# A change to a kernel

A Trainium2 kernel in raw Bass. Each change is traced through the code before it is run; then its result is given, and at the end why.

## The inputs

From the reference program:

~~~python
kernel_name = 'mk_recurrent_d1_jaxref_r8_36ad3b'
~~~

The reference program's inputs, by name, type and shape:

~~~text
L0_attn_X: float32 [2, 1024, 256]
L0_attn_S_n: float32 [2, 256]
L0_attn_W_Q: float32 [256, 256]
L0_attn_hh_b: float32 [256]
L0_attn_gn_weight: float32 [256]
L0_attn_gn_bias: float32 [256]
L0_ffn_Wr: float32 [32, 256]
L0_ffn_br: float32 [32]
L0_ffn_W1: float32 [32, 128, 256]
L0_ffn_W2: float32 [32, 256, 128]
L0_ffn_Ws1: float32 [256, 256]
L0_ffn_Ws2: float32 [256, 256]
~~~

## The kernel

This version passes the check below. Parts that the changes do not touch are left out, as marked.

~~~python
import numpy as np
import concourse.bass as bass
from concourse import mybir
from contextlib import ExitStack
ALU = mybir.AluOpType
ACT = mybir.ActivationFunctionType
AX = mybir.AxisListType
PE_ONLY = [mybir.EngineType.PE]
F32 = mybir.dt.float32
F16 = mybir.dt.float16
I32 = mybir.dt.int32
P = 128
B, T, D = 2, 1024, 256
KC = D // P
E, M = 32, 128
SH = 256
NS = SH // M
N = NS + E
G, EG = 8, E // 8
KG, K = 4, 6
NT = B * T // P
J = 4
NCH = NT // J
# ... lines 24 to 28 left out
DENSE = (4, 2, 0, 0)
BLOCKS = [c for c in range(NCH) if DENSE[c]]
dense_tiles = lambda c: range(c * J, c * J + DENSE[c])
routed_tiles = lambda c: range(c * J + DENSE[c], (c + 1) * J)
ROUTED = [j for c in range(NCH) for j in routed_tiles(c)]
NR = len(ROUTED)
ROUTED_CHUNKS = [c for c in range(NCH) if len(routed_tiles(c))]
seeds_of = lambda b: slice(E * sum(DENSE[c] for c in BLOCKS[:b]), E * sum(DENSE[c] for c in BLOCKS[:b + 1]))
experts_in = lambda c: J // DENSE[c]
first_routed = lambda c: sum(len(routed_tiles(i)) for i in range(c))
PAIRS = NT // 2
TILES = (K * P * NR + E * (P - 1)) // P
# ... lines 41 to 50 left out
HRING = 4
YRING = 9
KRING = 3
# ... lines 54 to 61 stand in the diff
SCALE = 2.5
MARK = 4.0
NONE = -1.0
MAGIC = 0x5F3759DF
RBITS = 10
TURNS = (P * NR + (1 << RBITS) - 1) >> RBITS
# ... lines 68 to 73 left out
def units():
    early = [("dense", BLOCKS[0], u) for u in range(NS)]
    early += [("shared", c, u) for c in ROUTED_CHUNKS for u in range(NS)]
    dense = [("dense", BLOCKS[0], u) for u in range(NS, N)]
    dense += [("dense", c, u) for c in BLOCKS[1:] for u in range(0, N, experts_in(c))]
    out = list(early)
# ... lines 80 to 86 stand in the diff
            return ctx.enter_context(nc.sbuf_tensor(name, shape, dt))
        def bank(name, shape, dt=F32):
            return ctx.enter_context(nc.psum_tensor(name, shape, dt))
        def sem(name):
            return ctx.enter_context(nc.semaphore(name))
        xs = sb("xs", [P, NT, D])
        xn16 = sb("xn16", [P, NT, 2, D], F16)
        xh = sb("xh", [P, 2, KC, NT * P], F16)
        wt = sb("wt", [P, N, 2, WCOLS], F16)
        acc = xs
        sm = xn16[:, :, :, :].rearrange("p j h d -> p j (h d)").bitcast(F32)
# ... lines 98 to 100 left out
        yk = stage[:, 0:KRING * K * D].rearrange("p (n k d) -> p n k d", k=K, d=D)
# ... lines 102 to 104 left out
        hd_of = lambda p: sm[:, p // J * 2 * J + p % J:p // J * 2 * J + p % J + J + 1:J, :]
        cst = sb("cst", [P, 3 * P + NR * K + 1 + E])
        ident = cst[:, 0:P]
        iota = cst[:, 2 * P:3 * P]
        code = cst[:, 3 * P:3 * P + NR * K].rearrange("p (i k) -> p i k", k=K)
        no_place = cst[:, 3 * P + NR * K:3 * P + NR * K + 1]
        incl_at = 3 * P + NR * K + 1
        id16 = sb("id16", [P, P], F16)
        tri16 = sb("tri16", [P, P], F16)
        incl16 = sb("incl16", [E, E], F16)
        iota6 = sb("iota6", [P, P, K], F16)
        ones16 = sb("ones16", [P, P], F16)
        wr_sb = sb("wr_sb", [P, KC, E])
        wrhi = sb("wrhi", [P, KC, E], F16)
        wrlo = sb("wrlo", [P, KC, E], F16)
        br_sb = sb("br_sb", [1, E])
        brhi = sb("brhi", [1, E], F16)
        brlo = sb("brlo", [1, E], F16)
        gate_bc = sb("gate_bc", [P, GRING, CH])
        wqhi = sb("wqhi", [P, KC, D], F16)
        wqlo = sb("wqlo", [P, KC, D], F16)
        hbs = sb("hbs", [P, D])
        gn_sb = sb("gn_sb", [P, 4])
# ... lines 128 to 133 stand in the diff
        vare = sb("vare", [P, NT])
        power = sb("power", [P, J])
        gseed = sb("gseed", [P, sum(DENSE) * E])
        gwork = sb("gwork", [P, sum(DENSE) * E])
        shift = sb("shift", [P, NT])
# ... lines 139 to 157 left out
        gate = sb("gate", [P, NT, E])
        tz = sb("tz", [P, 2, D])
        gt = tz[0:E, :, :].rearrange("e j d -> e (j d)")
# ... lines 161 to 177 left out
        wk = sb("wk", [P, NR, K])
# ... lines 179 to 188 left out
        xb = xgt[:, :].bitcast(F32).rearrange("p (j d) -> p j d", d=D)
# ... lines 190 to 199 left out
        flat_g = flat(0)
        prefix = flat(2)
        x_landed = [sem(f"x_landed{c}") for c in range(NCH)]
# ... lines 203 to 212 left out
        yk_landed = [sem(f"yk_landed{s}") for s in range(KRING)]
        x_again = [sem(f"x_again{c}") for c in range(NCH)]
# ... lines 215 to 222 left out
        xlo_ready = sem("xlo_ready")
# ... lines 224 to 232 left out
        gt_ready = sem("gt_ready")
# ... lines 234 to 255 left out
        shared_out = sem("shared_out")
        y_out = sem("y_out")
        y_act = sem("y_act")
        sum_done = sem("sum_done")
# ... lines 260 to 265 stand in the diff
        hd_ready = sem("hd_ready")
        hsq_ready = sem("hsq_ready")
# ... lines 268 to 276 stand in the diff
        dense_at = [k for k, u in enumerate(UNITS) if u[0] == "dense" and u[2] >= NS]
        dense_no = {k: n for n, k in enumerate(dense_at)}
        def width(k):
            kind, i, u = UNITS[k]
            return P * (len(tiles_of(i)) if kind == "slots" else J if kind == "dense" else J - DENSE[i])
        pairs_of = lambda tiles: [tiles[h:h + 2] for h in range(0, len(tiles), 2)]
        leaves = {}
        for k, (kind, i, u) in enumerate(UNITS):
            if kind == "slots":
                leaves[k] = pairs_of(tiles_of(i))
            elif kind == "shared" and u == NS - 1:
                leaves[k] = pairs_of(routed_tiles(i))
        exits = [(k, h) for k in sorted(leaves) for h in range(len(leaves[k]))]
# ... lines 290 to 302 stand in the diff
        VAR_AT = lambda p: Q_AT(p) + 4
        ROOT_AT = lambda h: VAR_AT(HALF * h + HALF - 1) + 1
        NORM_AT = lambda p: ROOT_AT(p // HALF) + NEWTON + p % HALF
        TURN_AT = lambda p: BIAS_AT(PAIRS - 1) + 1 + 2 * p
# ... lines 307 to 328 stand in the diff
            after = finish_at[j] = max(sums_at(j), after + 1)
# ... lines 330 to 338 stand in the diff
        act_relus = lambda k: sum(by_act(i) for i in range(k))
        def wait_relu(engine, k):
            if by_act(k):
                engine.wait_ge(relu_act, act_relus(k + 1))
            else:
                engine.wait_ge(relu_dve, k + 1 - act_relus(k + 1))
        low_by_dve = lambda k: k >= POOL_LOWS
        dve_lows = lambda k: sum(low_by_dve(i) for i in range(k))
        def wait_lo(engine, k):
            if low_by_dve(k):
                engine.wait_ge(lo_dve, dve_lows(k + 1))
            else:
                engine.wait_ge(lo_pool, k + 1 - dve_lows(k + 1))
        def wait_split(engine, s):
            if s < POOL_STEPS:
                engine.wait_ge(wlo_pool, s + 1)
            else:
                engine.wait_ge(wlo_dve, s - POOL_STEPS + 1)
        def wait_y(engine, v):
            if exit_by_act(*slot_exits[v]):
                engine.wait_ge(y_act, y_act_before(v + 1))
            else:
                engine.wait_ge(y_out, v + 1 - y_act_before(v + 1))
        left_at = lambda i: i + (1 if i == LAST else 2)
# ... lines 363 to 368 left out
        def wait_bank(engine, *use):
            n = use_no[use]
            if n < 3:
                engine.wait_ge(shared_out, len(shared_no))
                engine.wait_ge(gt_ready, len(BLOCKS))
            else:
                wait_y(engine, store_no[uses[n - 3]])
        @block.sync
        def _(sp):
# ... lines 378 to 380 left out
            def load_w(s):
                if s >= WRING:
                    wait_split(sp, s - WRING)
                at = s * WSTEP * WCOLS
                sp.dma_start(wst[:, s % WRING, :, :].rearrange("p a w -> p (a w)"), wts[:, at:at + WSTEP * WCOLS])\
                  .then_inc(w_landed[s % WRING], 16)
            def turn_slots(g):
                own = tiles_of(g)
                if g == 0:
                    sp.wait_ge(x_placed, 16 * NR * K)
                    sp.wait_ge(place_ready, 1)
                    sp.wait_ge(wqlo_ready, 1)
                if g >= TRING:
                    sp.wait_ge(l1_done, unit_at[("slots", g - TRING, 0)] + 1)
                sp.dma_start_transpose(xt[:, g % TRING, :, 0:len(own) * P], xtab[own[0] * P:(own[-1] + 1) * P, :])\
                  .then_inc(xt_landed[g % TRING], 16)
            def load_gate(n):
                if n >= GRING:
                    wait_relu(sp, dense_at[n - GRING])
                kind, c, u = UNITS[dense_at[n]]
                w = P * DENSE[c]
                sp.dma_start(gate_bc[:, n % GRING, :].rearrange("p (u w) -> p u w", w=w),
                             gtab[BLOCKS.index(c), u - NS:u - NS + experts_in(c), 0:w].partition_broadcast(P))\
                  .then_inc(g_landed[n % GRING], 16)
            def load_again(c):
# ... lines 406 to 412 stand in the diff
                sp.dma_start(dst, src).then_inc(consts_landed, 16)
            for c in range(1, NCH):
# ... lines 415 to 417 left out
            for dst, src in ((wq_sb[:, :, :], wq), (hbs[:, :], hh_b.partition_broadcast(P)), (gn_sb[:, :], gn),
                             (cos_sb[:, :, :], cos), (sin_sb[:, :, :], sin)):
                sp.dma_start(dst, src).then_inc(branch_landed, 16)
            def store_gates(b):
                sp.wait_ge(gt_ready, b + 1)
                sp.dma_start(gtab[b, :, 0:P * DENSE[BLOCKS[b]]], gt[:, 0:P * DENSE[BLOCKS[b]]]).then_inc(gt_stored, 16)
            sp.wait_ge(zero_ready, 1)
            own_rows = xtab.rearrange("(p n) w -> p (n w)", p=P)
            for n in range(0, TILES, CLEAR):
                sp.dma_start(own_rows[:, n * 2 * D:(n + CLEAR) * 2 * D], zeros).then_inc(x_cleared, 16)
# ... lines 428 to 430 left out
            sp.wait_ge(gt_stored, 16)
# ... lines 432 to 436 left out
            for k in range(EARLY, END + 1):
# ... lines 438 to 441 left out
                if k == GATES_AT + 2:
                    store_gates(1)
                    sp.wait_ge(gt_stored, 16 * len(BLOCKS))
# ... lines 445 to 455 left out
            for s in range(J):
                sp.wait_ge(out_stored[s], 16 * (NT // J))
        @block.gpsimd
        def _(pool):
            def row_rstd(c):
                cols = slice(c * J, (c + 1) * J)
                pool.wait_ge(var_ready, c + 1)
                nc.gpsimd.tensor_tensor(rstd[:, cols], vare[:, cols], power[:, :], ALU.pow).then_inc(root_ready, 1)
            def low_x(c):
                for j in range(c * J, (c + 1) * J):
                    pool.wait_ge(xhi_ready, j + 1)
                    nc.gpsimd.tensor_tensor(xn16[:, j, 1, :], xn[:, j % J, :], xn16[:, j, 0, :], ALU.subtract)\
                      .then_inc(xlo_ready, 1)
# ... lines 469 to 478 left out
            def gate_root(b):
                c = BLOCKS[b]
                pool.wait_ge(gate_ready, b + 1)
                own = gate[:, c * J:c * J + DENSE[c], :].rearrange("p j e -> p (j e)")
# ... lines 483 to 520 left out
            def place_x(i, k):
                nc.gpsimd.indirect_dma_start(xtab, bass.IndirectOffsetOnAxis(slot[:, i, k:k + 1], 0),
                                             xn16[:, ROUTED[i], :, :].rearrange("p h d -> p (h d)"), None)\
                  .then_inc(x_placed, 16)
            def place_y(v):
                own = leaves[slot_exits[v][0]][slot_exits[v][1]]
                wait_y(pool, v)
                for q, a in enumerate(own):
                    nc.gpsimd.indirect_dma_start(ytab, bass.IndirectOffsetOnAxis(place_of[:, a:a + 1], 0),
# ... lines 530 to 546 stand in the diff
            for i in range(NR):
                for k in range(K):
                    place_x(i, k)
            pool.wait_ge(place_ready, 1)
            for v in range(len(slot_exits)):
                place_y(v)
            for s in range(YRING):
                pool.wait_ge(y_stored[s], 16 * sum(len(leaves[k][h]) for k, h in slot_exits[s::YRING]))
# ... lines 555 to 565 stand in the diff
            def normalise(c):
                act.wait_ge(rstd_ready, c + 1)
                for j in range(c * J, (c + 1) * J):
                    if j >= J:
                        act.wait_ge(xlo_ready, j - J + 1)
                    nc.scalar.activation(xn[:, j % J, :], xs[:, j, :], ACT.Identity, scale=rstd[:, j:j + 1],
# ... lines 572 to 575 left out
            def high_x(j):
                act.wait_ge(xn_ready, j + 1)
                nc.scalar.activation(xn16[:, j, 0, :], xn[:, j % J, :], ACT.Copy).then_inc(xhi_ready, 1)
# ... lines 579 to 586 stand in the diff
                    act.wait_ge(picked, c - 1)
                nc.scalar.activation(th[:, c % 2, :, :].rearrange("p j e -> p (j e)"), flat_q[:, 0:J * E], ACT.Tanh,
                                     scale=0.5 / WR_SCALE).then_inc(th_ready, 1)
            def high_w(s):
                act.wait_ge(w_landed[s % WRING], 16 * (s // WRING + 1))
                if s < SCALED:
                    act.wait_ge(w_scaled, s + 1)
                    nc.scalar.activation(wt[:, s * WSTEP:(s + 1) * WSTEP, 0, :], wst[:, s % WRING, :, :], ACT.Copy)\
                      .then_inc(whi_ready, 1)
                elif s < POOL_STEPS:
                    nc.scalar.activation(wst[:, s % WRING, :, :], wst[:, s % WRING, :, :], ACT.Copy, scale=W_SCALE)
                    act.drain()
                    nc.scalar.activation(wt[:, s * WSTEP:(s + 1) * WSTEP, 0, :], wst[:, s % WRING, :, :], ACT.Copy)\
                      .then_inc(whi_ready, 1)
                else:
                    nc.scalar.activation(wt[:, s * WSTEP:(s + 1) * WSTEP, 0, :], wst[:, s % WRING, :, :], ACT.Copy,
                                         scale=W_SCALE).then_inc(whi_ready, 1)
            def copy_gates(b):
                n = DENSE[BLOCKS[b]]
# ... lines 606 to 614 stand in the diff
                    wait_lo(act, k - HP)
                nc.scalar.activation(hf[:, k % HP, 0:width(k)], hp[:, k % HP, 0:width(k)], ACT.Relu).then_inc(relu_act, 1)
            def square(k):
                gated = k in dense_no
                wait_relu(act, k)
                nc.scalar.activation(hf[:, k % HP, 0:width(k)], hf[:, k % HP, 0:width(k)], ACT.Square,
                                     scale=W_SCALE ** (-0.5 if gated else -1.0))
            def high(k):
                act.drain()
                nc.scalar.activation(hhi[:, k % HRING, 0:width(k)], hf[:, k % HP, 0:width(k)], ACT.Copy)\
                  .then_inc(hi_done, 1)
            def leave_shared(k):
                for h, own in enumerate(leaves[k]):
                    act.wait_ge(l2_done, exit_no[k, h] + 1)
                    nc.scalar.activation(acc[:, own[0]:own[-1] + 1, :], rot[:, shared_bank(h), 0:len(own), :], ACT.Copy,
                                         scale=1.0 / W_SCALE).then_inc(shared_out, 1)
            def leave_slots(k, h):
                own, v = leaves[k][h], store_no[k, h]
# ... lines 633 to 635 left out
                nc.scalar.activation(ysb[:, v % YRING, 0:len(own), :], rot[:, bank_of[k, h], 0:len(own), :], ACT.Copy).then_inc(y_act, 1)
            def leave_sum(c):
                for h, own in enumerate(pairs_of(dense_tiles(c))):
# ... lines 639 to 652 stand in the diff
            nc.scalar.activation(brhi[:, :], br_sb[:, :], ACT.Copy, scale=WR_SCALE)
            nc.scalar.activation(wrhi[:, :, :], wr_sb[:, :, :], ACT.Copy, scale=WR_SCALE).then_inc(consts_ready, 1)
            nc.scalar.activation(tri16[:, :], cst[:, P:2 * P], ACT.Copy)
            nc.scalar.activation(incl16[:, :], cst[0:E, incl_at:incl_at + E], ACT.Copy)
            nc.scalar.activation(iota6[:, :, :], iota.unsqueeze(2).broadcast_to([P, P, K]), ACT.Copy).then_inc(consts_ready, 1)
            def early(k):
# ... lines 659 to 670 left out
            early(0)
# ... lines 672 to 674 left out
            early(1)
# ... lines 676 to 678 left out
            for k in range(2, EARLY):
                early(k)
                if k - 2 in leaves:
# ... lines 682 to 685 left out
                if k == 6:
                    act.wait_ge(branch_landed, 16 * 5)
                    nc.scalar.activation(wqhi[:, :, :], wq_sb[:, :, :], ACT.Copy, scale=WQ_SCALE).then_inc(wq_ready, 1)
            for k in range(EARLY, END):
# ... lines 690 to 696 left out
                if k - 2 in leaves and UNITS[k - 2][0] == "shared":
# ... lines 698 to 701 left out
                    for b in range(1, len(BLOCKS)):
                        copy_gates(b)
# ... lines 704 to 709 stand in the diff
                for p in pairs_at(k, MEAN_AT):
                    act.wait_ge(hd_ready, p + 1)
                    nc.scalar.activation(hh[:, :, :], hd_of(p), ACT.Square).then_inc(hsq_ready, 1)
                for p in pairs_at(k, SM_AT):
                    act.wait_ge(st_ready, p + 1)
                    for ch in range(KC):
                        op = nc.scalar.activation(sm[:, p // J * 2 * J + ch * J + p % J, :],
                                                  bp[:, ch, :], ACT.Identity,
                                                  scale=gn_sb[:, ch:ch + 1], bias=gn_sb[:, 2 + ch:3 + ch])
                    op.then_inc(sm_ready, 1)
# ... lines 720 to 725 stand in the diff
        def _(pe):
            def transpose_x(i):
                if i >= 2:
                    pe.wait_ge(xh_ready, i - 1)
                for q in range(2):
                    j = 2 * i + q
                    pe.wait_ge(xlo_ready, j + 1)
                    for half in range(2):
                        for kc in range(KC):
                            mm = nc.tensor.transpose(turned(i % 2)[:, q, half * KC + kc, :],
                                                     xn16[:, j, half, kc * P:(kc + 1) * P], id16[:, :])
                mm.then_inc(xt_ready, 1)
            def router(c):
                pe.wait_ge(xh_ready, 2 * c + 2)
                if c > 0:
# ... lines 741 to 747 stand in the diff
                        nc.tensor.matmul(o, own[:, 0, kc, :], wrlo[:, kc, :], start=False, stop=False)
                        nc.tensor.matmul(o, own[:, 1, kc, :], wrhi[:, kc, :], start=False, stop=False)
                        mm = nc.tensor.matmul(o, own[:, 0, kc, :], wrhi[:, kc, :], start=False, stop=(kc == KC - 1))
                mm.then_inc(logits_ready, 1)
            def turn_gates(b):
                pe.wait_ge(groot_ready, b + 1)
                if b > 0:
                    pe.wait_ge(eoff_ready, 1)
                    pe.wait_ge(gt_ready, b)
                for q in range(DENSE[BLOCKS[b]]):
                    mm = nc.tensor.transpose(flat_g[0:E, q * P:(q + 1) * P], root[:, q, :], ident)
                mm.then_inc(gt_turned, 1)
            def count_before(c):
                n0, n1 = first_routed(c), first_routed(c + 1)
                pe.wait_ge(selm_ready, ROUTED_CHUNKS.index(c) + 1)
# ... lines 763 to 770 left out
            def count():
                pe.wait_ge(th_ready, NCH)
# ... lines 773 to 780 left out
            def experts():
                pe.wait_ge(gt_ready, 1)
# ... lines 783 to 785 left out
            def place(tiles):
                for i in tiles:
                    pe.wait_ge(one_ready, i + 1)
                    for k in range(K):
                        mm = nc.tensor.matmul(flat_q[:, 0:TILES], one_b[:, i % OHRING, :, k], one_a[:, i % OHRING, k, 0:TILES],
                                              start=(i == 0 and k == 0), stop=(i == NR - 1 and k == K - 1),
                                              skip_group_check=True)
                    mm.then_inc(one_used, 1)
            weights = wt[:, :, :, :].rearrange("p n h w -> p (n h w)")
            W2 = D
            LO = WCOLS
            at = {}
            def first(k):
# ... lines 799 to 801 left out
                if kind == "slots":
# ... lines 803 to 806 left out
                    at[k] = nc.values_load_multi_w_load_instructions(
                        eoff[0:1, tiles[0]:tiles[0] + len(tiles)], engines=PE_ONLY, min_val=NS * WOFF,
                        max_val=(N - 1) * WOFF,
                        skip_runtime_bounds_check_because="the vector engine holds it between these")[1]
                    for q, a in enumerate(tiles):
                        pe.wait_ge(xt_landed[i % TRING], 16 * (i // TRING + 1))
                        o = hp[:, k % HP, q * P:(q + 1) * P]
                        for kc in range(KC):
                            hi = weights[:, bass.ds(at[k][q] + kc * M, M)]
                            lo = weights[:, bass.ds(at[k][q] + (LO + kc * M), M)]
                            nc.tensor.matmul(o, hi, xt[:, i % TRING, kc, q * P:(q + 1) * P], start=(kc == 0), stop=False)
                            nc.tensor.matmul(o, hi, xt[:, i % TRING, KC + kc, q * P:(q + 1) * P], start=False, stop=False)
                            mm = nc.tensor.matmul(o, lo, xt[:, i % TRING, kc, q * P:(q + 1) * P], start=False, stop=(kc == KC - 1))
                else:
                    wait_split(pe, u // WSTEP)
                    own = slice(0, DENSE[i]) if kind == "dense" else slice(DENSE[i], J)
                    experts = range(u, u + (experts_in(i) if kind == "dense" else 1))
                    w = width(k) // len(experts)
                    for n, e in enumerate(experts):
# ... lines 826 to 832 stand in the diff
                mm.then_inc(l1_done, 1)
            def second_slots(k, h):
                own = leaves[k][h]
                wait_lo(pe, k)
                wait_bank(pe, k, h)
                for q, a in enumerate(own):
                    o = rot[:, bank_of[k, h], q, :]
                    s = a - tiles_of(UNITS[k][1])[0]
                    cols = slice(s * P, (s + 1) * P)
                    hi = weights[:, bass.ds(at[k][s] + W2, D)]
                    lo = weights[:, bass.ds(at[k][s] + (LO + W2), D)]
                    nc.tensor.matmul(o, hhi[:, k % HRING, cols], hi, start=True, stop=False, skip_group_check=True)
                    nc.tensor.matmul(o, hlo[:, k % HRING, cols], hi, start=False, stop=False, skip_group_check=True)
                    mm = nc.tensor.matmul(o, hhi[:, k % HRING, cols], lo, start=False, stop=True, skip_group_check=True)
# ... lines 847 to 853 stand in the diff
                        pe.wait_ge(shared_out, before[-1] + 1)
                    elif h == 1:
                        pe.wait_ge(eoff_ready, 1)
                    for q in range(len(own)):
# ... lines 858 to 864 stand in the diff
                            mm = nc.tensor.matmul(o, hhi[:, s, hcols], lo, start=False, stop=(u == NS - 1),
                                                  skip_group_check=True)
                    mm.then_inc(l2_done, 1)
            def second_dense(k):
                kind, c, u = UNITS[k]
                wait_lo(pe, k)
                if u == 0 and c != BLOCKS[0]:
                    pe.wait_ge(sum_out, sum(1 for i, h in sums if i < c))
                w = P * DENSE[c]
                for n in range(experts_in(c)):
                    e = u + n
# ... lines 876 to 882 stand in the diff
                        mm = nc.tensor.matmul(o, hhi[:, k % HRING, hcols], lo, start=False, stop=(e == N - 1),
                                              skip_group_check=True)
# ... lines 885 to 890 stand in the diff
                else:
# ... lines 892 to 900 stand in the diff
                                              skip_group_check=True)
                mm.then_inc(q_ready, 1)
            def turn_branch(p):
                pe.wait_ge(hnorm_ready, p + 1)
                if p > 0:
                    pe.wait_ge(sm_ready, p)
                else:
                    pe.wait_ge(hpre_ready, PAIRS)
                for ch in range(KC):
                    for half in range(2):
                        mm = nc.tensor.transpose(bp[:, ch, half * P:(half + 1) * P], hd_of(p)[:, half, ch * P:(ch + 1) * P], ident)
# ... lines 912 to 914 left out
            for c in range(NCH):
# ... lines 916 to 920 left out
            for k in range(2, NU + 3):
# ... lines 922 to 929 left out
                    count()
                if k == 6:
# ... lines 932 to 938 stand in the diff
                if 2 <= k < NU:
                    first(k)
                before = UNITS[k - 2][0] if 2 <= k < NU + 2 else ""
                if k >= 3 and UNITS[k - 3][0] == "dense":
                    second_dense(k - 3)
                if before == "shared" and k - 2 in leaves:
                    second_shared(k - 2)
                for i in leaving(k):
                    if i != LAST:
                        second_slots(i, 0)
# ... lines 949 to 954 stand in the diff
                    turn_branch(p)
        @block.vector
        def _(dve):
            def spread(c):
# ... lines 959 to 966 left out
                cols = slice(c * J, (c + 1) * J)
                nc.vector.tensor_scalar(vare[:, cols], mv[:, cols, 1], 1e-5, None, ALU.add).then_inc(var_ready, 1)
            def shifts(c):
                cols = slice(c * J, (c + 1) * J)
                dve.wait_ge(root_ready, c + 1)
                nc.vector.scalar_tensor_tensor(shift[:, cols], mv[:, cols, 0], -1.0, rstd[:, cols], ALU.mult, ALU.mult)\
                  .then_inc(rstd_ready, 1)
            def pick(c):
                dve.wait_ge(th_ready, c + 1)
                dve.drain()
                nc.vector.tensor_scalar(ss[:, :, :], th[:, c % 2, :, :], 0.5, 0.5, ALU.mult, ALU.add)
# ... lines 978 to 1012 left out
            def weigh(c):
                own = gate[:, c * J:(c + 1) * J, :]
# ... lines 1015 to 1023 left out
                if c in BLOCKS:
                    cols = seeds_of(BLOCKS.index(c))
# ... lines 1026 to 1029 left out
                    nc.vector.tensor_scalar(gseed[:, cols].bitcast(I32), gwork[:, cols].bitcast(I32), -1.0, float(MAGIC),
                                            ALU.mult, ALU.add).then_inc(gate_ready, 1)
# ... lines 1032 to 1043 left out
            def rotate(p):
                dve.wait_ge(q_ready, p + 1)
                part = p % J
# ... lines 1047 to 1054 left out
            def add_bias(p):
# ... lines 1056 to 1060 left out
                nc.vector.scalar_tensor_tensor(hpre[:, :, ROPE:D], bp[:, :, ROPE:D], 0.0, bias(ROPE, D),
                                               ALU.max, ALU.add).then_inc(hpre_ready, 1)
            def group_mean(p):
# ... lines 1064 to 1066 left out
                if p == 0:
                    dve.wait_ge(x_placed, 16 * NR * K)
                nc.vector.scalar_tensor_tensor(grouped(hd_of(p)), per_group(gmean), -1.0 / GW, grouped(hh),
                                               ALU.mult, ALU.add).then_inc(hd_ready, 1)
# ... lines 1071 to 1073 left out
            def group_root(step):
                dve.drain()
                if step == 0:
                    nc.vector.tensor_scalar(gvar, gvar, 1.0 / GW, 1e-5, ALU.mult, ALU.add)
# ... lines 1078 to 1080 left out
                    nc.vector.tensor_scalar(grstd.bitcast(I32), ghalf, -1.0, float(MAGIC), ALU.mult, ALU.add)
                else:
# ... lines 1083 to 1086 left out
                    nc.vector.scalar_tensor_tensor(grstd, gnewt, 1.5, grstd, ALU.add, ALU.mult)
# ... lines 1088 to 1091 left out
            def slot_gates(i):
                n = min(2, NR - i)
                j = ROUTED[i]
                e = eq[:, 0:n, :, :]
                nc.vector.tensor_tensor(e, dest[:, i:i + n, :].unsqueeze(2).broadcast_to([P, n, K, E]),
                                        top_s[:, i:i + n, 0:K].unsqueeze(3).broadcast_to([P, n, K, E]), ALU.is_equal)
# ... lines 1098 to 1104 stand in the diff
                w = width(k)
                o, z = hf[:, k % HP, 0:w], hp[:, k % HP, 0:w]
                if k in dense_no:
# ... lines 1108 to 1117 left out
            def leave_slots(k, h):
                own, v = leaves[k][h], store_no[k, h]
                dve.wait_ge(l2_done, exit_no[k, h] + 1)
                if v >= YRING:
                    dve.wait_ge(y_stored[v % YRING], 32 * (v // YRING))
# ... lines 1123 to 1138 stand in the diff
                if i >= OHRING:
                    dve.wait_ge(one_used, i - OHRING + 1)
# ... lines 1141 to 1147 left out
            def read_places():
                dve.wait_ge(one_used, NR)
# ... lines 1150 to 1152 left out
                nc.vector.tensor_scalar(spare, iota[:, 0:TILES], no_place, None, ALU.add)
                dve.drain()
                nc.vector.scalar_tensor_tensor(spare, flat_q[:, 0:TILES], 0.0, spare, ALU.is_equal, ALU.mult)
                nc.vector.scalar_tensor_tensor(number, number, float(SPAN), which, ALU.mult, ALU.add)
                dve.drain()
                nc.vector.scalar_tensor_tensor(place_of[:, :], number, float(-F32_EXP0), spare, ALU.add, ALU.add)\
                  .then_inc(place_ready, 1)
            def gate_root(step):
                c = BLOCKS[1]
                own = gate[:, c * J:c * J + DENSE[c], :].rearrange("p j e -> p (j e)")
# ... lines 1163 to 1212 left out
            nc.vector.tensor_scalar(slot[:, :, :], top_s[:, :, 0:K], -1.0, None, ALU.add).then_inc(slot_ready, 1)
# ... lines 1214 to 1222 left out
            nc.vector.tensor_scalar(eoff[:, :], eoff[:, :], float(NS * WOFF), None, ALU.add).then_inc(eoff_ready, 1)
# ... lines 1224 to 1233 left out
            for k in range(EARLY, END):
# ... lines 1235 to 1258 left out
                for i in range(0, NR, 2):
# ... lines 1260 to 1263 left out
                for p in pairs_at(k, ROT_AT):
                    rotate(p)
                for p in pairs_at(k, BIAS_AT):
                    add_bias(p)
                for p in pairs_at(k, MEAN_AT):
# ... lines 1269 to 1273 left out
                        group_root(k - ROOT_AT(h) + 1)
                for p in pairs_at(k, VAR_AT):
# ... lines 1276 to 1283 stand in the diff
    from concourse.bass_utils import run_bass_kernel_spmd
    arr = lambda a: np.asarray(a)
# ... lines 1286 to 1288 left out
    w1 = w1.reshape(N, M, KC, P).transpose(3, 0, 2, 1).reshape(P, N, D)
# ... lines 1290 to 1295 left out
    token = P * np.arange(NR)[None, :, None] + rows[:, None, None]
    exponent = K * (token >> RBITS) + np.arange(K)[None, None, :] - EXP0
    code = (1 + (token & (1 << RBITS) - 1) / (1 << RBITS)) * 2.0 ** exponent
    consts = np.concatenate([
        np.eye(P), rows[:, None] < rows[None, :], np.tile(rows, (P, 1)), code.reshape(P, NR * K),
# ... lines 1301 to 1303 left out
    gn = np.concatenate([arr(L0_attn_gn_weight).reshape(KC, P).T, arr(L0_attn_gn_bias).reshape(KC, P).T], axis=1)
    arrays = {
        "x": flat(arr(L0_attn_X).reshape(NT, P, D)),
# ... lines 1307 to 1325 left out
~~~

## The check

Each version is built for the chip and then run in the instruction-level simulator with its race detector on. The run must end, and the outputs must be finite and agree with the reference within bounds. A version can fail by a data race, a semaphore race, a deadlock, NaN or inf, wrong values, a read of memory that it has not written, or a refusal by the build. The simulator fills memory that was never written with NaN and refuses most reads of bytes that still belong to an earlier tile.

## Change 1, to the kernel above

~~~diff
--- before.py
+++ after.py
@@ -54,8 +54,8 @@
 OHRING = 4
 CLEAR = 7
 GRING = 3
-LEAD = 27
-ADDS = 4
+LEAD = 30
+AMONG = (5, 8, 11, 14, 17, 20)
 W_SCALE = 64.0
 WQ_SCALE = 256.0
 WR_SCALE = 64.0
@@ -80,7 +80,9 @@
     out += dense[:LEAD]
     for g in range(GROUPS):
         out.append(("slots", g, 0))
-    return out + dense[LEAD:], len(early)
+        if g in AMONG:
+            out.append(dense[LEAD + AMONG.index(g)])
+    return out + dense[LEAD + len(AMONG):], len(early)
 def build(nc, x, wts, wr, br, wq, hh_b, gn, cos, sin, consts, out, xtab, ytab, gtab):
     with ExitStack() as ctx:
         def sb(name, shape, dt=F32):
@@ -128,6 +130,7 @@
         cos_sb = sb("cos_sb", [P, T // P, ROPE])
         sin_sb = sb("sin_sb", [P, T // P, ROPE])
         xn = sb("xn", [P, J, D])
+        xq = xn[:, :, :].rearrange("p j d -> p (j d)").bitcast(F16).rearrange("p (b g n) -> p b g n", b=2, g=2 * KC)
         stats = sb("stats", [P, NT, 6])
         mv = sb("mv", [P, NT, 2])
         rstd = sb("rstd", [P, NT])
@@ -260,6 +263,7 @@
         sum_out = sem("sum_out")
         wq_ready = sem("wq_ready")
         wqlo_ready = sem("wqlo_ready")
+        xq_ready = sem("xq_ready")
         q_ready = sem("q_ready")
         hpre_ready = sem("hpre_ready")
         hh_ready = sem("hh_ready")
@@ -268,9 +272,13 @@
         hnorm_ready = sem("hnorm_ready")
         st_ready = sem("st_ready")
         sm_ready = sem("sm_ready")
-        yk_used = sem("yk_used")
+        yk_weighed = sem("yk_weighed")
+        yk_dve = sem("yk_dve")
+        yk_pool = sem("yk_pool")
+        wk_ready = sem("wk_ready")
         tz_ready = sem("tz_ready")
-        rows_ready = sem("rows_ready")
+        rows_dve = sem("rows_dve")
+        rows_pool = sem("rows_pool")
         UNITS, EARLY = units()
         NU = len(UNITS)
         unit_at = {u: k for k, u in enumerate(UNITS)}
@@ -290,13 +298,13 @@
         exit_no = {kh: n for n, kh in enumerate(exits)}
         slot_exits = [kh for kh in exits if UNITS[kh[0]][0] == "slots"]
         store_no = {kh: v for v, kh in enumerate(slot_exits)}
-        exit_by_act = lambda k, h: h == 1 and UNITS[k][1] % 2 == 1 and len(leaves[k]) > 1
+        exit_by_act = lambda k, h: h == 1
         y_act_before = lambda v: sum(exit_by_act(*kh) for kh in slot_exits[:v])
         shared_bank = lambda h: 1 + h
         shared_no = {kh: v for v, kh in enumerate(kh for kh in exits if kh not in store_no)}
         sums = [(c, h) for c in BLOCKS for h in range(len(pairs_of(dense_tiles(c))))]
         last_of = {c: unit_at[("dense", c, N - experts_in(c))] for c in BLOCKS}
-        Q_AT = lambda p: EARLY + LEAD + 3 * p
+        Q_AT = lambda p: EARLY + LEAD - 4 + 3 * p
         ROT_AT = lambda p: Q_AT(p) + 1
         BIAS_AT = lambda p: Q_AT(p) + 2
         MEAN_AT = lambda p: Q_AT(p) + 3
@@ -307,22 +315,27 @@
         SM_AT = lambda p: TURN_AT(p) + 1
         WK_AT = lambda i: EARLY + LEAD + 3 + i
         HOT_AT = lambda i: EARLY + 1 + 2 * i
-        HOT_END = HOT_AT(NR - 1) + 2
+        PLACE_AT = lambda i: HOT_AT(i) + 2
+        HOT_END = PLACE_AT(NR - 1) + 1
         GROOT_AT = lambda n: EARLY + 10 + 2 * n
         GATES_AT = GROOT_AT(NEWTON) + 1
         assert HOT_END < Q_AT(0) and GATES_AT + 3 < EARLY + LEAD
         assert SM_AT(PAIRS - 1) < NU and ROOT_AT(0) + NEWTON - 1 <= VAR_AT(HALF)
         assert all(TURN_AT(p) > NORM_AT(p) for p in range(PAIRS))
         LAST = unit_at[("slots", GROUPS - 1, 0)]
-        ADD_AT = LAST + 8
-        adds_by = lambda k: max(0, min(NR * K, ADDS * (k - ADD_AT + 1)))
+        ADD_AT = LAST + 6
+        TILE_AT = lambda i: ADD_AT + i // 2 * 2
+        by_pool = lambda i: i % 2 == 1
+        dve_tiles = lambda i: sum(not by_pool(n) for n in range(i))
+        pool_tiles = lambda i: sum(by_pool(n) for n in range(i))
+        steps_of = lambda i, k: range((k - TILE_AT(i)) * K // 2, (k - TILE_AT(i) + 1) * K // 2) if 0 <= k - TILE_AT(i) < 2 else ()
         def sums_at(j):
             pair = j // (2 * J) * J + j % J
             if j in ROUTED:
-                whole = ADD_AT + (K * (ROUTED.index(j) + 1) + ADDS - 1) // ADDS
+                whole = TILE_AT(ROUTED.index(j)) + 2
             else:
                 whole = last_of[j // J] + 4
-            return max(whole, SM_AT(pair) + 1)
+            return max(whole, SM_AT(pair) + 1, LAST + 2)
         FINISH = sorted(range(NT), key=sums_at)
         finish_at, after = {}, 0
         for j in FINISH:
@@ -330,9 +343,21 @@
         finishing = lambda k: [j for j in FINISH if finish_at[j] == k]
         END = after + 2
         AGAIN = sorted(range(NCH), key=lambda c: min(finish_at[j] for j in range(c * J, (c + 1) * J)))
+        finish_by_pool = lambda j: j not in ROUTED or by_pool(ROUTED.index(j))
+        pool_rows = lambda f: sum(finish_by_pool(j) for j in FINISH[:f])
+        def wait_rows(engine, f):
+            if finish_by_pool(FINISH[f]):
+                engine.wait_ge(rows_pool, pool_rows(f + 1))
+            else:
+                engine.wait_ge(rows_dve, f + 1 - pool_rows(f + 1))
+        def wait_added(engine, i):
+            if by_pool(i):
+                engine.wait_ge(yk_pool, pool_tiles(i + 1))
+            else:
+                engine.wait_ge(yk_dve, dve_tiles(i + 1))
         block = ctx.enter_context(nc.Block())
         pairs_at = lambda k, at: [p for p in range(PAIRS) if at(p) == k]
-        by_quad = lambda a: a[:, :, :, :].rearrange("p h k (c r jj) -> p h k c r jj", c=NCH, jj=J)
+        by_tiles = xh[:, :, :, :].rearrange("p h k (c jj r) -> p h k c jj r", c=NCH, jj=J)
         x_chunk = lambda a, c: a[c * J:(c + 1) * J].rearrange("n p d -> (n p) d").rearrange("(r jj) d -> r jj d", jj=J)
         x_tile = lambda a, j: a.rearrange("n p d -> (n p) d").rearrange("(c r jj) d -> c jj r d", c=NCH, jj=J)[j // J, j % J]
         by_act = lambda k: k < EARLY or UNITS[k][0] == "slots"
@@ -406,7 +431,7 @@
                 sp.wait_ge(l1_done, LAST + 1)
                 sp.dma_start(xb[:, c * J:(c + 1) * J, :], x_chunk(x, c)).then_inc(x_again[c], 16)
             def store_out(f):
-                sp.wait_ge(rows_ready, f + 1)
+                wait_rows(sp, f)
                 sp.dma_start(x_tile(out, FINISH[f]), xb[:, FINISH[f], :]).then_inc(out_stored[f % J], 16)
             load_x(0)
             for dst, src in ((cst[:, :], consts), (wr_sb[:, :, :], wr), (br_sb[:, :], br)):
@@ -530,17 +555,26 @@
                                                  ysb[:, v % YRING, q, :], None).then_inc(y_stored[v % YRING], 16)
             def load_results(i):
                 if i >= KRING:
-                    pool.wait_ge(yk_used, K * (i - KRING + 1))
+                    wait_added(pool, i - KRING)
                 turn, first = i * P >> RBITS, i * P & (1 << RBITS) - 1
                 rows = ytab[0:PLACES, :].rearrange("(r m) d -> r m d", m=SPAN)[first:first + P, K * turn:K * (turn + 1), :]
                 nc.gpsimd.dma_start(yk[:, i % KRING, :, :], rows).then_inc(yk_landed[i % KRING], 16)
+            def add_weighed(i):
+                j, own = ROUTED[i], yk[:, i % KRING, :, :]
+                pool.wait_ge(yk_weighed, K * pool_tiles(i + 1))
+                nc.gpsimd.tensor_tensor(own[:, 0:3, :], own[:, 0:3, :], own[:, 3:6, :], ALU.add)
+                pool.drain()
+                nc.gpsimd.tensor_tensor(acc[:, j, :], acc[:, j, :], own[:, 0, :], ALU.add)
+                nc.gpsimd.tensor_tensor(own[:, 1, :], own[:, 1, :], own[:, 2, :], ALU.add)
+                pool.drain()
+                nc.gpsimd.tensor_tensor(acc[:, j, :], acc[:, j, :], own[:, 1, :], ALU.add).then_inc(yk_pool, 1)
             def finish(j):
                 pool.wait_ge(tz_ready, FINISH.index(j) + 1)
                 pool.wait_ge(sm_ready, j // (2 * J) * J + j % J + 1)
                 nc.gpsimd.tensor_tensor(acc[:, j, :], tz[:, FINISH.index(j) % 2, :], sm[:, j, :], ALU.mult)
                 pool.drain()
                 pool.wait_ge(x_again[j // J], 16)
-                nc.gpsimd.tensor_tensor(xb[:, j, :], acc[:, j, :], xb[:, j, :], ALU.add).then_inc(rows_ready, 1)
+                nc.gpsimd.tensor_tensor(xb[:, j, :], acc[:, j, :], xb[:, j, :], ALU.add).then_inc(rows_pool, 1)
             pool.wait_ge(xlo_ready, NT)
             pool.wait_ge(slot_ready, 1)
             pool.wait_ge(x_cleared, 16 * (TILES // CLEAR))
@@ -555,11 +589,14 @@
             for i in range(KRING):
                 load_results(i)
             for k in range(LAST, END):
-                for i in range(adds_by(k - 1) // K, adds_by(k) // K):
-                    if i + KRING < NR:
-                        load_results(i + KRING)
+                for i in range(NR):
+                    if k == TILE_AT(i) + 1 and by_pool(i):
+                        add_weighed(i)
+                for i in range(KRING, NR):
+                    if k == TILE_AT(i - KRING) + 1:
+                        load_results(i)
                 for j in FINISH:
-                    if max(finish_at[j] + 1, LAST) == k:
+                    if max(finish_at[j] + 1, LAST) == k and finish_by_pool(j):
                         finish(j)
         @block.scalar
         def _(act):
@@ -579,8 +616,15 @@
             def copy_x(c):
                 for i in (2 * c, 2 * c + 1):
                     act.wait_ge(xt_ready, i + 1)
-                    own = by_quad(xh)[:, :, :, c, :, 2 * (i % 2):2 * (i % 2) + 2].rearrange("p h k r t -> p t (h k) r")
+                    own = xh[:, :, :, 2 * i * P:(2 * i + 2) * P].rearrange("p h k (t r) -> p t (h k) r", t=2)
                     nc.scalar.activation(own, turned(i % 2), ACT.Copy).then_inc(xh_ready, 1)
+            def order_x(p):
+                if p >= 2:
+                    act.wait_ge(q_ready, p - 1)
+                c, part = divmod(p, 2)
+                own = by_tiles[:, :, :, c, :, part * P // 2:(part + 1) * P // 2].rearrange("p h k jj r -> p (h k) r jj")
+                nc.scalar.activation(xq[:, p % 2, :, :].rearrange("p g (r jj) -> p g r jj", jj=J), own, ACT.Copy)\
+                  .then_inc(xq_ready, 1)
             def tanh_z(c):
                 act.wait_ge(logits_ready, c + 1)
                 if c >= 2:
@@ -606,9 +650,7 @@
                 act.wait_ge(gt_turned, b + 1)
                 if b > 0:
                     act.wait_ge(gt_stored, 16 * b)
-                nc.scalar.activation(gt[:, 0:n * P].rearrange("e (r j) -> e j r", j=n),
-                                     flat_g[0:E, 0:n * P].rearrange("e (j r) -> e j r", j=n), ACT.Copy)\
-                  .then_inc(gt_ready, 1)
+                nc.scalar.activation(gt[:, 0:n * P], flat_g[0:E, 0:n * P], ACT.Copy).then_inc(gt_ready, 1)
             def relu(k):
                 act.wait_ge(l1_done, k + 1)
                 if k >= HP:
@@ -639,14 +681,20 @@
                     act.wait_ge(sum_done, BLOCKS.index(c) + 1)
                     nc.scalar.activation(acc[:, own[0]:own[-1] + 1, :], dp[:, h, 0:len(own), :], ACT.Copy,
                                          scale=1.0 / W_SCALE).then_inc(sum_out, 1)
+            def weigh_result(i, k):
+                if k == 0:
+                    act.wait_ge(yk_landed[i % KRING], 16 * (i // KRING + 1))
+                    act.wait_ge(wk_ready, i // 2 + 1)
+                nc.scalar.activation(yk[:, i % KRING, k, :], yk[:, i % KRING, k, :], ACT.Copy, scale=wk[:, i, k:k + 1])\
+                  .then_inc(yk_weighed, 1)
             def silu_sum(j):
                 f = FINISH.index(j)
                 if j in ROUTED:
-                    act.wait_ge(yk_used, K * (ROUTED.index(j) + 1))
+                    wait_added(act, ROUTED.index(j))
                 else:
                     act.wait_ge(sum_out, 1 + max(n for n, (c, h) in enumerate(sums) if c == j // J))
                 if f >= 2:
-                    act.wait_ge(rows_ready, f - 1)
+                    wait_rows(act, f - 2)
                 nc.scalar.activation(tz[:, f % 2, :], acc[:, j, :], ACT.Silu).then_inc(tz_ready, 1)
             act.wait_ge(consts_landed, 16 * 3)
             nc.scalar.activation(id16[:, :], ident, ACT.Copy)
@@ -704,6 +752,10 @@
                 for i in leaving(k):
                     if exit_by_act(i, 1):
                         leave_slots(i, 1)
+                for p in pairs_at(k + 2, Q_AT):
+                    if p == 0:
+                        act.wait_ge(xlo_ready, NT)
+                    order_x(p)
                 for p in pairs_at(k, BIAS_AT):
                     act.wait_ge(hpre_ready, p + 1)
                     nc.scalar.activation(hh[:, :, :], hpre[:, :, :], ACT.Tanh, scale=1.0 / WQ_SCALE).then_inc(hh_ready, 1)
@@ -720,6 +772,10 @@
                 for c in BLOCKS:
                     if k == last_of[c] + 3:
                         leave_sum(c)
+                for i in range(NR):
+                    if by_pool(i):
+                        for n in steps_of(i, k):
+                            weigh_result(i, n)
                 for j in finishing(k):
                     silu_sum(j)
         @block.tensor
@@ -741,7 +797,7 @@
                     pe.wait_ge(th_ready, c)
                 for q in range(J):
                     o = flat_q[:, q * E:(q + 1) * E]
-                    own = by_quad(xh)[:, :, :, c, :, q]
+                    own = by_tiles[:, :, :, c, q, :]
                     nc.tensor.matmul(o, ones16[0:1, :], brhi[:, :], start=True, stop=False)
                     nc.tensor.matmul(o, ones16[0:1, :], brlo[:, :], start=False, stop=False)
                     for kc in range(KC):
@@ -826,7 +882,7 @@
                         o = hp[:, k % HP, n * w:(n + 1) * w]
                         for kc in range(KC):
                             hi, lo = wt[:, e, 0, kc * M:(kc + 1) * M], wt[:, e, 1, kc * M:(kc + 1) * M]
-                            xhi, xlo = by_quad(xh)[:, 0, kc, i, :, own], by_quad(xh)[:, 1, kc, i, :, own]
+                            xhi, xlo = by_tiles[:, 0, kc, i, own, :], by_tiles[:, 1, kc, i, own, :]
                             nc.tensor.matmul(o, hi, xhi, start=(kc == 0), stop=False)
                             nc.tensor.matmul(o, hi, xlo, start=False, stop=False)
                             mm = nc.tensor.matmul(o, lo, xhi, start=False, stop=(kc == KC - 1))
@@ -847,7 +903,6 @@
                 mm.then_inc(l2_done, 1)
             def second_shared(k):
                 wait_lo(pe, k)
-                n = J - DENSE[UNITS[k][1]]
                 for h, own in enumerate(leaves[k]):
                     before = [v for (i, b), v in shared_no.items() if b == h and v < shared_no[k, h]]
                     if before:
@@ -858,7 +913,7 @@
                         o = rot[:, shared_bank(h), q, :]
                         for u in range(NS):
                             s = (k - 1 + u) % HRING
-                            hcols = slice(2 * h + q, n * P, n)
+                            hcols = slice((2 * h + q) * P, (2 * h + q + 1) * P)
                             hi, lo = wt[:, u, 0, W2:W2 + D], wt[:, u, 1, W2:W2 + D]
                             nc.tensor.matmul(o, hhi[:, s, hcols], hi, start=(u == 0), stop=False, skip_group_check=True)
                             nc.tensor.matmul(o, hlo[:, s, hcols], hi, start=False, stop=False, skip_group_check=True)
@@ -876,7 +931,7 @@
                     hi, lo = wt[:, e, 0, W2:W2 + D], wt[:, e, 1, W2:W2 + D]
                     for q in range(DENSE[c]):
                         o = dp[:, q // 2, q % 2, :]
-                        hcols = slice(n * w + q, (n + 1) * w, DENSE[c])
+                        hcols = slice(n * w + q * P, n * w + (q + 1) * P)
                         nc.tensor.matmul(o, hhi[:, k % HRING, hcols], hi, start=(e == 0 and q % 2 == 0), stop=False,
                                          skip_group_check=True)
                         nc.tensor.matmul(o, hlo[:, k % HRING, hcols], hi, start=False, stop=False, skip_group_check=True)
@@ -885,6 +940,7 @@
                 if k == last_of[c]:
                     mm.then_inc(sum_done, 1)
             def queries(p):
+                pe.wait_ge(xq_ready, p + 1)
                 if p == 0:
                     pe.wait_ge(wqlo_ready, 1)
                     pe.wait_ge(place_ready, 1)
@@ -892,9 +948,9 @@
                     pe.wait_ge(hpre_ready, p)
                 for half in range(2):
                     o = bp[:, half, :]
-                    cols = slice((2 * p + half) * P, (2 * p + half + 1) * P)
+                    cols = slice(half * P, (half + 1) * P)
                     for kc in range(KC):
-                        hi, lo = xh[:, 0, kc, cols], xh[:, 1, kc, cols]
+                        hi, lo = xq[:, p % 2, kc, cols], xq[:, p % 2, KC + kc, cols]
                         nc.tensor.matmul(o, hi, wqhi[:, kc, :], start=(kc == 0), stop=False, skip_group_check=True)
                         nc.tensor.matmul(o, hi, wqlo[:, kc, :], start=False, stop=False, skip_group_check=True)
                         mm = nc.tensor.matmul(o, lo, wqhi[:, kc, :], start=False, stop=(kc == KC - 1),
@@ -932,7 +988,6 @@
                     bases()
                 if k == 7:
                     experts()
-                place([i for i in range(NR) if HOT_AT(i) + 1 == k])
                 if k == GATES_AT + 1:
                     for b in range(1, len(BLOCKS)):
                         turn_gates(b)
@@ -949,6 +1004,7 @@
                 for i in leaving(k):
                     for h in range(i != LAST, len(leaves[i])):
                         second_slots(i, h)
+                place([i for i in range(NR) if PLACE_AT(i) == k])
                 for p in pairs_at(k, Q_AT):
                     queries(p)
                 for p in pairs_at(k, TURN_AT):
@@ -1098,7 +1154,7 @@
                 dve.drain()
                 nc.vector.tensor_tensor(e, e, gate[:, j:j + n, :].unsqueeze(2).broadcast_to([P, n, K, E]), ALU.mult)
                 dve.drain()
-                nc.vector.tensor_reduce(wk[:, i:i + n, :], e, AX.X, ALU.add)
+                nc.vector.tensor_reduce(wk[:, i:i + n, :], e, AX.X, ALU.add).then_inc(wk_ready, 1)
             def relu(k):
                 dve.wait_ge(l1_done, k + 1)
                 wait_lo(dve, k - HP)
@@ -1123,16 +1179,23 @@
                 elif v == 0:
                     dve.wait_ge(wlo_pool, POOL_STEPS)
                 nc.vector.tensor_copy(ysb[:, v % YRING, 0:len(own), :], rot[:, bank_of[k, h], 0:len(own), :]).then_inc(y_out, 1)
-            def add(n):
-                i, k = n // K, n % K
+            def add(i, k):
                 j = ROUTED[i]
                 if k == 0:
                     dve.wait_ge(yk_landed[i % KRING], 16 * (i // KRING + 1))
-                if n == 0:
-                    dve.wait_ge(shared_out, len(shared_no))
-                nc.vector.scalar_tensor_tensor(acc[:, j, :], yk[:, i % KRING, k, :], wk[:, i, k:k + 1],
-                                               acc[:, j, :], ALU.mult, ALU.add).then_inc(yk_used, 1)
-                dve.drain()
+                op = nc.vector.scalar_tensor_tensor(acc[:, j, :], yk[:, i % KRING, k, :], wk[:, i, k:k + 1],
+                                                    acc[:, j, :], ALU.mult, ALU.add)
+                if k == K - 1:
+                    op.then_inc(yk_dve, 1)
+                dve.drain()
+            def finish(j):
+                f = FINISH.index(j)
+                dve.wait_ge(tz_ready, f + 1)
+                dve.wait_ge(sm_ready, j // (2 * J) * J + j % J + 1)
+                nc.vector.tensor_tensor(acc[:, j, :], tz[:, f % 2, :], sm[:, j, :], ALU.mult)
+                dve.drain()
+                dve.wait_ge(x_again[j // J], 16)
+                nc.vector.tensor_tensor(xb[:, j, :], acc[:, j, :], xb[:, j, :], ALU.add).then_inc(rows_dve, 1)
             def one_hot(i):
                 if i == 0:
                     dve.wait_ge(x_cleared, 16 * (TILES // CLEAR))
@@ -1276,8 +1339,15 @@
                     group_var(p)
                 for p in pairs_at(k, NORM_AT):
                     group_norm(p)
-                for n in range(adds_by(k - 1), adds_by(k)):
-                    add(n)
+                if k == ADD_AT:
+                    dve.wait_ge(shared_out, len(shared_no))
+                for i in range(NR):
+                    if not by_pool(i):
+                        for n in steps_of(i, k):
+                            add(i, n)
+                for j in finishing(k - 1):
+                    if not finish_by_pool(j):
+                        finish(j)
 def kernel(L0_attn_X, L0_attn_S_n, L0_attn_W_Q, L0_attn_hh_b, L0_attn_gn_weight, L0_attn_gn_bias,
            L0_ffn_Wr, L0_ffn_br, L0_ffn_W1, L0_ffn_W2, L0_ffn_Ws1, L0_ffn_Ws2):
     import concourse.bacc as bacc
~~~

### Trace

1. Hunks, in order.
- LEAD 27→30; ADDS dropped; AMONG puts six dense units between slot units.
- `xq`: fp16 view of `xn`. New semaphores: xq_ready, yk_weighed/yk_dve/yk_pool, wk_ready, rows_dve/rows_pool.
- `exit_by_act` is `h == 1`; Q_AT 4 units earlier relative to LEAD; PLACE_AT, TILE_AT and steps_of new, sums_at changed.
- Helpers `wait_rows`, `wait_added`; `by_tiles` replaces `by_quad`.
- Sync: store_out waits through wait_rows.
- Pool: load_results wait, `add_weighed`, finish only for its own tiles.
- ACT: copy_x layout, `order_x`, copy_gates layout, `weigh_result`, silu_sum waits.
- PE: tile-major operands, contiguous hcols, queries from xq, place moved.
- DVE: wk_ready, `add(i, k)`, its own `finish`.

2. Units. N = 34, NS = 2. `dense` has 32 + 17 = 49 entries. LEAD takes [0..29], AMONG takes [30..35], the tail holds 13. TILES = (7680+4064)//128 = 91. With four tiles per group that is 23 groups (J = 4), so slots fill EARLY+30..EARLY+58 with six dense units among them; LAST = EARLY+58 and NU = EARLY+72. AMONG's largest is 20. The last group would hold 3 tiles, hence two leaves, so dropping `len(leaves[k]) > 1` leaves `(LAST, 1)` valid. `tiles_of` is in a left-out line.

3. Asserts. NR = 10, so PLACE_AT(9) = EARLY+21, HOT_END = EARLY+22 < Q_AT(0) = EARLY+26. Q_AT(7) = EARLY+47, TURN_AT(0) = EARLY+50, SM_AT(7) = EARLY+65 < NU. The ROOT/VAR relation is shift-invariant. GATES_AT does not depend on LEAD, while its bound grew. They hold.

4. Layout. `turned` is written per q, then half*KC+kc, then row. copy_x writes `xh[..., 2*i*P:(2*i+2)*P]` as (t, h k, r): tile 2i+t at columns (2i+t)*P. `by_tiles` column (c*4+jj)*128+r is the same place. Router c reads tiles 4c..4c+3 after `xh_ready` 2c+2. Hidden columns become tile-major, and hcols `n*w + q*P` and `(2*h+q)*P` select one tile each. Gates: flat_g is q-major and is now copied straight, so gt columns match hp columns. Consistent at every reader.

5. Does xq give the token order queries had? For p = 3: c = 1, part = 1, rows 64..127, output order (r jj), so tokens c*512 + 4r + jj = 768..1023, which is pair 3. Size: xn holds 4*256*4 = 4096 B, xq 2*4*256*2 = 4096 B. `(h k)` has strides KC*NT*P and NT*P, which merge. Group index h*KC+kc matches `kc` for high and `KC + kc` for low. Right values.

6. Who still uses xn when xq is written? ACT wrote it and read it in high_x; Pool reads it in low_x, closed by `act.wait_ge(xlo_ready, NT)`. Rewrite for p ≥ 2 waits `q_ready, p - 1`, so queries(p-2) has finished. PE waits `xq_ready, p + 1`. order_x(p) runs at Q_AT(p)-2 and queries(p-2) at Q_AT(p)-6, so no cycle. ACT reads xh that it wrote units earlier, with `act.drain()` in `high` between. Any other view on xn would be in a left-out line.

7. Place. one_hot(i) at HOT_AT(i) waits for place(i-4), at PE unit HOT_AT(i)-6. The last place is at EARLY+21 and HOT_END is a unit later, so the count `one_used, NR` is reachable. PE waits `one_ready, i + 1` at a later unit than the producer. No cycle.

8. Slot exits. h = 0 goes to DVE, h = 1 to ACT, each in increasing v; wait_y splits the count by y_act_before. For v = 5, three exits (1, 3, 5) make y_act 3, as it should. ACT's first exit is now v = 1. Does it overwrite staging that Pool still reads? DVE guards v = 0 by `wlo_pool, POOL_STEPS`; ACT's lines 633-635 are left out. Its exit follows l2_done, and PE passed `wait_split(pe, u // WSTEP)` for 30 leading dense units, in step order. POOL_STEPS is not printed, but if it lies within those steps this orders the Pool reads first.

9. PE order at LAST+1: (21,0), (21,1), (22,0), (22,1), which is exit order. Bank reuse is three uses back: (22,1) waits for (21,0), which DVE empties in that same unit on l2_done. It ends. At other units second_dense(k-3) precedes first(k+1), so the hhi ring of 4 is free before relu(k+1) sees l1_done.

10. Dense block 0 now ends at group 8. Block 1's u = 0 comes after group 11; `sum_out` is awaited, and leave_sum runs on ACT at last_of+3, well earlier than PE needs it. It writes acc = xs tiles 0..3, whose x was consumed by the normalisation; the later x comes from xb. Closed. load_gate's schedule on SP is left out.

11. Additions. steps_of gives 0..2 then 3..5. Tile 0 on DVE, tile 1 weighed by ACT at ADD_AT and ADD_AT+1. Pool waits `yk_weighed, K * pool_tiles(i + 1)`: 6 for tile 1, 30 for tile 9. The sum: own0..2 += own3..5, drain, acc += own0, own1 += own2, drain, acc += own1. All six enter once. All operands are SBUF, legal for Pool.

12. Ring of 3. At ADD_AT+1 Pool does add_weighed(1), then loads 3 (waits yk_dve 1) and 4 (yk_pool 1). At ADD_AT+3: add_weighed(3), loads 5 and 6. Last: tile 9 replaces tile 6 after ADD_AT+7; its weighing is at ADD_AT+8. Loads precede use. wk_ready rises 5 times; tile 9 waits 5. ACT's scale read is thus ordered. Is acc's shared part ordered before Pool's read? ACT itself wrote it, and yk_weighed comes from later ACT work after drains. DVE waits shared_out at ADD_AT.

13. Finish. finish_at strictly rises, so each row semaphore counts in FINISH order. silu f waits rows f-2; the finisher runs at finish_at+1 ≤ k-1. Pool's place_y queue ends after LAST's exits at LAST+1, and `LAST + 2` keeps silu behind that. DVE finish(k-1) and Pool both get END-1 = after+1, so the last tile is covered. DVE drains between acc's write and its read, and waits tz_ready, sm_ready and x_again. tz slot reuse is guarded by wait_rows on whichever engine read it.

14. Weighing. No printed line yields a fault. The riskiest new access is ACT's write of xq over xn, closed by `act.wait_ge(xlo_ready, NT)` and `act.wait_ge(q_ready, p - 1)`. What remains is in left-out lines: load_gate's schedule, ACT's slot-exit guard and other views of xn. Forecast: it passes.

Verdict before the run: it passes the check (chance of passing: 80 in 100).

### Result

The version passed the check. It also gave the right result on a Trainium2 chip.

## Why change 1 passed

A near version deadlocked:

~~~text
DeadlockException: Deadlock detected!
simulate(): machine quiescent with 15 timeline(s) still parked — deadlock:
  Core 0: PL waits for ACT, ACT waits for PL.
  Core 0: PL is stuck at I-867 (RegisterMove, just before kernel.py:554): y_act (Sem185) is 20 and must be >= 21. ACT I-1690 (Activation, kernel.py:678) would add 1, but comes 8 instructions after I-1679, where ACT is stuck; 2 more instructions would add to it.
  Core 0: ACT is stuck at I-1679 (Activation, kernel.py:698): rows_pool (Sem205) is 0 and must be >= 1. PL I-914 (TensorTensor, kernel.py:577) would add 1, but comes 28 instructions after I-867, where PL is stuck; 10 more instructions would add to it.
[cut]
~~~

From that version to this one:

~~~diff
--- before.py
+++ after.py
@@ -336,5 +336,5 @@
             else:
                 whole = last_of[j // J] + 4
-            return max(whole, SM_AT(pair) + 1)
+            return max(whole, SM_AT(pair) + 1, LAST + 2)
         FINISH = sorted(range(NT), key=sums_at)
         finish_at, after = {}, 0
~~~

Pool's queue runs every `place_y(v)` before any `finish(j)`. Each `place_y` calls `wait_y`, so Pool's first row needs all slot exits, including the ACT ones (`exit_by_act` is `h == 1`). ACT's `silu_sum` for f >= 2 calls `wait_rows(act, f - 2)`. A third silu placed in ACT's order before its last slot exit therefore closes a cycle.

Without `LAST + 2`, tiles 0..3 finish at `SM_AT(pair) + 1`, which is EARLY+52, 54, 56 and 58, while LAST = EARLY+58. At EARLY+56 ACT has left groups 0..19, so y_act is 20. Its third silu then waits for rows_pool >= 1.

The message shows this state: Pool at y_act 20 of 21, ACT at rows_pool 0 of 1. One further `y_act` increment plus "2 more" makes 23, the number of slot groups. One row plus "10 more" makes 11, Pool's tiles (6 dense, 5 routed).

`return max(whole, SM_AT(pair) + 1, LAST + 2)` puts every silu at EARLY+60 or later. The last ACT exit is at LAST+1, because `left_at` adds 1 for LAST and 2 otherwise. ACT then never waits on a Pool row while Pool needs an ACT exit. The deciding rule, that each engine blocks in program order, shows in the code and the message.

The trace in hindsight. Step 13 decided it: place_y ends after LAST's exits at LAST+1, "and `LAST + 2` keeps silu behind that". It names the line that differs but does not count the cycle that the line prevents. Step 14 ranks the xq write as riskiest, whereas the near version broke on the term step 13 cites. Recounts agree: LAST = EARLY+58, NU = EARLY+72, SM_AT(7) = EARLY+65, weighing counts 6 and 30. The message's totals support step 2's 23 groups.

Steps 2, 6, 8, 10 and 14 left points to left-out lines: `tiles_of`, other views of xn, ACT's slot-exit guard and `load_gate`'s schedule. The result shows no failure from them under the check or in the chip run.

To carry over. When a change moves slot exits or finishing work between engines that each run a fixed program order, list each engine's waits in that order and check that no silu waiting on a Pool row comes before an ACT exit that Pool's earlier `place_y` still needs.
